# A change to a kernel

A Trainium2 kernel in raw Bass. Each change is traced through the code before it is run; then its result is given, and at the end why.

## The inputs

From the reference program:

~~~python
kernel_name = 'mk_seq_preln_d1_jaxref_r8_38cda3'
_drawn_inputs = setup_inputs
def setup_inputs(seed: int=0):
    np.random.seed(seed)
    _w = jnp.asarray
    def _L0_attn_setup():
        import jax, jax.numpy as jnp
        import numpy as np
        HEADS, D_MODEL, D_V = (16, 128, 64)
        D_K = D_MODEL // HEADS
        key = jax.random.key(seed)
        k1, k2, k3, k4, k5 = jax.random.split(key, 5)
        B, T = (2, 256)
        s = 1.0 / np.sqrt(D_MODEL)
        return {'x': jax.random.normal(k1, (B, T, D_MODEL), dtype=jnp.float32), 'Wq': jax.random.normal(k2, (D_MODEL, HEADS * D_K), dtype=jnp.float32) * s, 'Wk': jax.random.normal(k3, (D_MODEL, HEADS * D_K), dtype=jnp.float32) * s, 'Wv': jax.random.normal(k4, (D_MODEL, HEADS * D_V), dtype=jnp.float32) * s, 'Wo': jax.random.normal(k5, (HEADS * D_V, D_MODEL), dtype=jnp.float32) * (1.0 / np.sqrt(HEADS * D_V))}
    _L0_attn_in = _L0_attn_setup()
    def _L0_ffn_setup():
        import jax, jax.numpy as jnp
        import numpy as np
        NUM_EXPERTS = 8
        EXPERT_CAPACITY = 2.0
        key = jax.random.key(seed)
        k1, k2, k3, k4 = jax.random.split(key, 4)
        B, T, C, H, E = (4, 512, 128, 512, NUM_EXPERTS)
        x = jax.random.normal(k1, (B, T, C), jnp.float32)
        gate_w = jax.random.normal(k2, (C, E), jnp.float32) * 0.02
        w1 = jax.random.normal(k3, (E, C, H), jnp.float32) * 0.02
        w2 = jax.random.normal(k4, (E, H, C), jnp.float32) * 0.02
        return {'x': x, 'gate_w': gate_w, 'w1': w1, 'w2': w2}
    _L0_ffn_in = _L0_ffn_setup()
    _d = {'L0_attn_x': _L0_attn_in['x'], 'L0_attn_Wq': _L0_attn_in['Wq'], 'L0_attn_Wk': _L0_attn_in['Wk'], 'L0_attn_Wv': _L0_attn_in['Wv'], 'L0_attn_Wo': _L0_attn_in['Wo'], 'L0_ffn_gate_w': _L0_ffn_in['gate_w'], 'L0_ffn_w1': _L0_ffn_in['w1'], 'L0_ffn_w2': _L0_ffn_in['w2']}
    _x0 = _d['L0_attn_x']
    _d['L0_attn_x'] = jax.random.normal(jax.random.fold_in(jax.random.key(seed), 1), (16, 256, 128), dtype=_x0.dtype)
    del _x0
    return _d
def setup_inputs(seed=0):
    import zlib
    import numpy as np
    out = dict(_drawn_inputs(seed))
    spreads = {}
    factors = {'L0_ffn_gate_w': 5.358, 'L0_ffn_w1': 4.79, 'L0_ffn_w2': 4.711}
    for name, (base, spread) in spreads.items():
        noise = np.random.default_rng([zlib.crc32(name.encode()), seed]).standard_normal(out[name].shape)
        drawn = base * np.exp(spread * noise) if base else spread * noise
        out[name] = jnp.asarray(drawn.astype(out[name].dtype))
    for name, factor in factors.items():
        out[name] = (out[name] * factor).astype(out[name].dtype)
    return out
~~~

## The kernel

This version passes the check below. Parts that the changes do not touch are left out, as marked.

~~~python
import numpy as np
import concourse.bass as bass
from concourse import mybir
from contextlib import ExitStack
F32 = mybir.dt.float32
F32R = mybir.dt.float32r
BF16 = mybir.dt.bfloat16
ALU = mybir.AluOpType
ACT = mybir.ActivationFunctionType
AX = mybir.AxisListType
P = 128
B, T, D = 16, 256, 128
TB = T // P
H, DK, DV = 16, 8, 64
HG = 4
G = H // HG
ROWS = P // HG
UNITS = B * G
E, FF = 8, 512
CAP = 2 * T // E
HC = FF // P
EPS = 1e-5
MASKED = -1e30
RING = 2
def has(index, n):
    return not isinstance(index, int) or 0 <= index < n
def await_count(engine, sem, count):
    if not isinstance(count, int) or count > 0:
        engine.wait_ge(sem, count)
def bcast(ap, axis, n):
    ap = ap.unsqueeze(axis)
    shape = list(ap.shape)
    shape[axis] = n
    return ap.broadcast_to(shape)
def f32(ap):
    return ap.bitcast(F32)
def block_kernel(nc, x, w_q, w_k, w_v, w_o, gate_w, w1, w2, out):
    x_tiles = x.rearrange("b (t p) d -> p (b t) d", p=P)
    out_tiles = out.rearrange("b (t p) d -> p (b t) d", p=P)
    with ExitStack() as ctx:
        def sb(name, shape, dt=F32, scope=ctx):
            return scope.enter_context(nc.sbuf_tensor(name, shape, dt))
        def sem(name, scope=ctx):
            return scope.enter_context(nc.semaphore(name))
# ... lines 45 to 47 left out
        gate_logit = sb("gate_logit", [P, B * TB, E])
        ident = sb("ident", [P, P])
        w1_raw = sb("w1_raw", [P, E, FF])
        w2_sb = sb("w2_sb", [P, E, HC, D])
        experts_loaded = sem("experts_loaded")
        attention(nc, x_tiles, w_q, w_k, w_v, w_o, gate_w, w1, w2,
                  x_all, xg_hi, xg_lo, gate_logit, ident, w1_raw, w2_sb, experts_loaded)
        experts(nc, out_tiles, x_all, xg_hi, xg_lo, gate_logit, ident, w1_raw, w2_sb,
                experts_loaded)
def attention(nc, x_tiles, w_q, w_k, w_v, w_o, gate_w, w1, w2,
              x_all, xg_hi, xg_lo, gate_logit, ident, w1_raw, w2_sb, experts_loaded):
    with ExitStack() as ctx:
        def sb(name, shape, dt=F32):
            return ctx.enter_context(nc.sbuf_tensor(name, shape, dt))
        def ps(name, shape):
            return ctx.enter_context(nc.psum_tensor(name, shape, F32))
        def sem(name):
            return ctx.enter_context(nc.semaphore(name))
        wqk_raw = sb("wqk_raw", [P, 2, H * DK])
        wv_raw = sb("wv_raw", [P, H * DV])
        wqk_hi = sb("wqk_hi", [P, 2, H, 4, DK], F32R)
        wqk_lo = sb("wqk_lo", [P, 2, H, 4, DK], F32R)
        wv_hi = sb("wv_hi", [P, H * DV], F32R)
        wv_lo = sb("wv_lo", [P, H * DV], F32R)
        wo_sb = sb("wo_sb", [P, H * DV // P, D])
        gate_sb = sb("gate_sb", [P, E])
        ident_bf = sb("ident_bf", [P, P], BF16)
        causal = sb("causal", [P, P], BF16)
        neg_half = sb("neg_half", [P, TB])
        eps_sb = sb("eps_sb", [P, TB])
        low_row = sb("low_row", [P, 2, HG, 4, DK])
        low_diag = sb("low_diag", [P, 2, P])
        minus_low = sb("minus_low", [P, 2])
        holds_wait = sb("holds_wait", [P, 1])
        bn6 = sb("bn6", [P, TB, 6])
        mv1 = sb("mv1", [P, TB, 2])
        var1 = sb("var1", [P, TB])
        rstd1 = sb("rstd1", [P, TB])
# ... lines 86 to 89 left out
        rstd2 = sb("rstd2", [P, TB])
        xn2 = sb("xn2", [P, TB, D])
        xn2T = sb("xn2T", [P, T])
        xT_hi = [sb(f"xT_hi{r}", [P, T], F32R) for r in range(RING)]
        xT_lo = [sb(f"xT_lo{r}", [P, T], F32R) for r in range(RING)]
        v_sb = [sb(f"v_sb{r}", [P, TB, H * DV]) for r in range(RING)]
        ctxT = [sb(f"ctxT{r}", [P, H * DV // P, T]) for r in range(RING)]
        qk_hi = [sb(f"qk_hi{r}", [P, 2, T], F32R) for r in range(RING)]
        qT = [sb(f"qT{r}", [P, T], F32R) for r in range(RING)]
        k_diag = [sb(f"k_diag{r}", [P, HG, T], F32R) for r in range(RING)]
        neg_max = sb("neg_max", [P, RING, 2, HG])
        sums = sb("sums", [P, RING, 2, HG])
        inv = sb("inv", [P, RING, 2, HG])
        prob = [sb(f"prob{r}", [P, HG * 3 * P]) for r in range(RING)]
        probn = [sb(f"probn{r}", [P, HG * 3 * P]) for r in range(RING)]
        probT = [sb(f"probT{r}", [P, HG * 3 * P]) for r in range(RING)]
        s0_ps = ps("s0_ps", [P, HG, P])
        s1_ps = ps("s1_ps", [P, HG, T])
        t_ps = [ps(f"t_ps{r}", [P, 512]) for r in range(RING)]
        ctx_ps = ps("ctx_ps", [P, 2, T])
        misc_ps = [ps(f"misc_ps{r}", [P, 512]) for r in range(RING)]
        x_loaded = [sem(f"x_loaded{i}") for i in range(4)]
        wqk_loaded = sem("wqk_loaded")
        wv_loaded = sem("wv_loaded")
        wo_loaded = sem("wo_loaded")
        consts = sem("consts")
        consts2 = sem("consts2")
        low_rows = sem("low_rows")
        low_diags = sem("low_diags")
        lows_ready = sem("lows_ready")
        diag_zero = sem("diag_zero")
        w_hi = sem("w_hi")
        w_lo = sem("w_lo")
        bn1_done = sem("bn1_done")
        stats1 = sem("stats1")
        var1_done = sem("var1_done")
        rstd1_done = sem("rstd1_done")
        xn1_ready = sem("xn1_ready")
        xT_done = sem("xT_done")
        xT_hi_done = sem("xT_hi_done")
        xT_ready = sem("xT_ready")
        qk_done = sem("qk_done")
        qk_hi_done = sem("qk_hi_done")
        qk_ready = sem("qk_ready")
        v_done = sem("v_done")
        v_ready = sem("v_ready")
        s0_done = sem("s0_done")
        s1_done = sem("s1_done")
        max0 = sem("max0")
        max1 = sem("max1")
        exp0 = sem("exp0")
        exp1 = sem("exp1")
        inv0 = sem("inv0")
        inv1 = sem("inv1")
# ... lines 144 to 162 left out
        XPART = B // 4
        def batches(engine, batch):
            for b in range(-2, 4):
                batch(b, b % 2)
            with engine.Fori(2, (B - 2) // 2) as pair:
                for k in range(2):
                    batch(pair * 2 + k, k)
            for b in range(B - 2, B + 3):
                batch(b, b % 2)
        block = ctx.enter_context(nc.Block())
        @block.sync
        def _(sp):
            sp.dma_start(x_all[:, 0:XPART * TB, :], x_tiles[:, 0:XPART * TB, :]).then_inc(x_loaded[0], 16)
            sp.dma_start(wqk_raw[:, 0, :], w_q).then_inc(wqk_loaded, 16)
            sp.dma_start(wqk_raw[:, 1, :], w_k).then_inc(wqk_loaded, 16)
            sp.dma_start(wv_raw[:, :], w_v).then_inc(wv_loaded, 16)
            sp.dma_start(wo_sb[:, :, :], w_o.rearrange("(c p) n -> p c n", p=P)).then_inc(wo_loaded, 16)
            sp.dma_start(gate_sb[:, :], gate_w).then_inc(wo_loaded, 16)
            for i in range(1, 4):
                part = slice(i * XPART * TB, (i + 1) * XPART * TB)
                sp.dma_start(x_all[:, part, :], x_tiles[:, part, :]).then_inc(x_loaded[i], 16)
            sp.dma_start(w1_raw[:, :, :], w1.rearrange("e c h -> c e h")).then_inc(experts_loaded, 16)
            sp.dma_start(w2_sb[:, :, :, :], w2.rearrange("e (k p) c -> p e k c", p=P)).then_inc(experts_loaded, 16)
        @block.gpsimd
        def _(pool):
            nc.gpsimd.memset(ident[:, :], 0.0).then_inc(consts, 1)
            nc.gpsimd.memset(ident_bf[:, :], 0.0).then_inc(consts, 1)
            nc.gpsimd.memset(causal[:, :], 0.0).then_inc(consts, 1)
            nc.gpsimd.memset(neg_half[:, :], -0.5)
            nc.gpsimd.memset(eps_sb[:, :], EPS).then_inc(consts, 1)
            pool.wait_ge(consts, 4)
            for m in (ident, ident_bf):
                nc.gpsimd.affine_select(out=m[:, :], in_=m[:, :], compare_op=ALU.not_equal, fill=1.0, base=0,
                                        pattern=[[-1, P]], channel_multiplier=1).then_inc(consts2, 1)
            nc.gpsimd.affine_select(out=causal[:, :], in_=causal[:, :], compare_op=ALU.is_ge, fill=MASKED,
                                    base=0, pattern=[[-1, P]], channel_multiplier=1).then_inc(consts2, 1)
            def batch(b, par):
                for j in range(G):
                    u, r = b * G + j, j % RING
                    if has(u, UNITS):
                        pool.wait_ge(inv0, u + 1)
                        await_count(pool, t_done, (u - 1) * 3)
                        nc.gpsimd.tensor_tensor(
                            probn[r][:, 0:HG * P].rearrange("p (i k) -> p i k", i=HG),
                            prob[r][:, 0:HG * P].rearrange("p (i k) -> p i k", i=HG),
                            bcast(inv[:, r, 0, :], 2, P), ALU.mult).then_inc(normed, 1)
                    if j == 3 and has(b + 2, B):
                        pool.wait_ge(stats1, b + 3)
                        nc.gpsimd.tensor_tensor(var1[:, :], mv1[:, :, 1], eps_sb[:, :], ALU.add).then_inc(var1_done, 1)
                        pool.wait_ge(var1_done, b + 3)
                        nc.gpsimd.tensor_tensor(rstd1[:, :], var1[:, :], neg_half[:, :], ALU.pow).then_inc(rstd1_done, 1)
                    if j == 0 and has(b - 2, B):
                        pool.wait_ge(stats2, b - 1)
                        nc.gpsimd.tensor_tensor(var2[:, :], mv2[:, :, 1], eps_sb[:, :], ALU.add).then_inc(var2_done, 1)
                        pool.wait_ge(var2_done, b - 1)
                        nc.gpsimd.tensor_tensor(rstd2[:, :], var2[:, :], neg_half[:, :], ALU.pow).then_inc(rstd2_done, 1)
                    if has(u, UNITS):
                        pool.wait_ge(inv1, u + 1)
                        nc.gpsimd.tensor_tensor(
                            probn[r][:, HG * P:].rearrange("p (i k) -> p i k", i=HG),
                            prob[r][:, HG * P:].rearrange("p (i k) -> p i k", i=HG),
                            bcast(inv[:, r, 1, :], 2, T), ALU.mult).then_inc(normed, 1)
            batches(pool, batch)
        @block.scalar
        def _(act):
            act.wait_ge(wqk_loaded, 32)
            for w in range(2):
                nc.scalar.activation(wqk_hi[:, w, :, :, :],
                                     bcast(wqk_raw[:, w, :].rearrange("p (h d) -> p h d", h=H), 2, 4),
                                     ACT.Copy, scale=(DK ** -0.5 if w == 0 else 1.0)).then_inc(w_hi, 1)
            act.wait_ge(wv_loaded, 16)
            nc.scalar.activation(wv_hi[:, :], wv_raw[:, :], ACT.Copy).then_inc(w_hi, 1)
            def exps(r, block_, scores, keys, first, done):
                for i in range(HG):
                    last = nc.scalar.activation(
                        prob[r][:, first + i * keys:first + (i + 1) * keys], scores[:, i, :], ACT.Exp,
                        bias=neg_max[:, r, block_, i:i + 1], accum_out=sums[:, r, block_, i:i + 1])
                last.then_inc(done, 1)
            def batch(b, par):
                for j in range(G):
                    u = b * G + j
                    r1, r2, rm = (j + 1) % RING, j % RING, (j + 1) % RING
                    if has(u + 2, UNITS):
                        act.wait_ge(qk_done, u + 3)
                        await_count(act, qk_ready, u + 1)
                        nc.scalar.activation(qk_hi[r2][:, :, :],
                                             misc_ps[(3 * j) % 2][:, :].rearrange("p (a t) -> p a t", a=2),
                                             ACT.Copy).then_inc(qk_hi_done, 1)
                    if has(u + 1, UNITS):
                        act.wait_ge(max0, u + 2)
                        await_count(act, normed, u * 2)
                        exps(r1, 0, s0_ps, P, 0, exp0)
                    if has(u - 1, UNITS):
                        act.wait_ge(t_done, (u - 1) * 3 + 1)
                        await_count(act, ctx_done, u - 2)
                        nc.scalar.activation(probT[rm][:, 0:512], t_ps[rm][:, :], ACT.Copy).then_inc(t_act, 1)
                    if j == 1 and has(b + 1, B):
                        act.wait_ge(xT_done, b + 2)
                        nc.scalar.activation(xT_hi[1 - par][:, :], misc_ps[(3 * j + 1) % 2][:, 0:T],
                                             ACT.Copy).then_inc(xT_hi_done, 1)
                    if has(u + 2, UNITS):
                        w, q = u + 2, (j + 2) % G
                        vb = par if j < 2 else 1 - par
                        act.wait_ge(v_done, w + 1)
                        await_count(act, ctx_done, w - q - G)
                        nc.scalar.activation(v_sb[vb][:, q % 2, (q // 2) * 512:(q // 2 + 1) * 512],
                                             misc_ps[(3 * j) % 2][:, :], ACT.Copy).then_inc(v_ready, 1)
                    if has(u + 1, UNITS):
                        act.wait_ge(max1, u + 2)
                        exps(r1, 1, s1_ps, T, HG * P, exp1)
                    if has(u - 1, UNITS):
                        act.wait_ge(t_done, (u - 1) * 3 + 2)
                        nc.scalar.activation(probT[rm][:, 512:1024], t_ps[1 - rm][:, :], ACT.Copy).then_inc(t_act, 1)
                    if j == 2 and has(b - 2, B):
                        act.wait_ge(xn2_ready, b - 1)
                        nc.scalar.activation(xg_hi[:, bass.ds((b - 2) * TB, TB), :], xn2[:, :, :],
                                             ACT.Copy).then_inc(xg_hi_done, 1)
            batches(act, batch)
        @block.vector
        def _(dve):
            nc.vector.memset(low_row[:, :, :, :, :], 0.0).then_inc(low_rows, 1)
            dve.wait_ge(low_rows, 1)
            nc.vector.memset(low_row[:, 0, :, 2:4, :], -1.0)
            nc.vector.memset(low_row[:, 1, :, 1, :], -1.0)
            nc.vector.memset(low_row[:, 1, :, 3, :], -1.0).then_inc(low_rows, 1)
            dve.wait_ge(low_rows, 2)
            dve.wait_ge(consts2, 3)
            nc.vector.tensor_tensor(low_diag[:, :, :], low_row[:, :, :, :, :].rearrange("p a i r d -> p a (i r d)"),
                                    bcast(ident[:, :], 1, 2), ALU.mult).then_inc(low_diags, 1)
            dve.wait_ge(low_diags, 1)
            nc.vector.tensor_reduce(out=minus_low[:, :], in_=low_diag[:, :, :], axis=AX.X,
                                    op=ALU.add).then_inc(lows_ready, 1)
            for r in range(RING):
                nc.vector.memset(f32(k_diag[r][:, :, :]), 0.0).then_inc(diag_zero, 1)
            dve.wait_ge(lows_ready, 1)
            dve.wait_ge(diag_zero, RING)
            dve.wait_ge(w_hi, 2)
            nc.vector.scalar_tensor_tensor(
                out=wqk_lo[:, 0, :, 0, :],
                in0=wqk_raw[:, 0, :].rearrange("p (h d) -> p h d", h=H), scalar=DK ** -0.5,
                in1=f32(wqk_hi[:, 0, :, 0, :]), op0=ALU.mult, op1=ALU.subtract).then_inc(w_lo, 1)
            nc.vector.tensor_tensor(wqk_lo[:, 1, :, 0, :], wqk_raw[:, 1, :].rearrange("p (h d) -> p h d", h=H),
                                    f32(wqk_hi[:, 1, :, 0, :]), ALU.subtract).then_inc(w_lo, 1)
            dve.wait_ge(w_lo, 2)
            for w in range(2):
                nc.vector.tensor_copy(wqk_lo[:, w, :, 1:4, :], bcast(f32(wqk_lo[:, w, :, 0, :]), 2, 3)).then_inc(w_lo, 1)
            dve.wait_ge(w_hi, 3)
            nc.vector.tensor_tensor(wv_lo[:, :], wv_raw[:, :], f32(wv_hi[:, :]), ALU.subtract).then_inc(w_lo, 1)
            def norm_stats(src, bn, mv, bn_done, bn_count, stats_done):
                nc.vector.memset(holds_wait[:, :], 0.0)
                for tb in range(TB):
                    last = nc.vector.bn_stats(bn[:, tb, :], src(tb))
                last.then_inc(bn_done, 1)
                dve.wait_ge(bn_done, bn_count)
                nc.vector.memset(holds_wait[:, :], 0.0)
                for tb in range(TB):
                    last = nc.vector.bn_aggr(mv[:, tb, :], bn[:, tb, :])
                last.then_inc(stats_done, 1)
            def norm(dst, src, mv, rstd, done):
                for tb in range(TB):
                    last = nc.vector.tensor_scalar(dst[:, tb, :], src(tb), mv[:, tb, 0:1], rstd[:, tb:tb + 1],
                                                   ALU.subtract, ALU.mult)
                last.then_inc(done, 1)
            def batch(b, par):
                for j in range(G):
                    u = b * G + j
                    r1, r2, rm = (j + 1) % RING, j % RING, (j + 1) % RING
                    if has(u + 1, UNITS):
                        dve.wait_ge(s1_done, u + 2)
                        nc.vector.tensor_reduce(out=neg_max[:, r1, 1, :], in_=s1_ps[:, :, :], axis=AX.X,
                                                op=ALU.max, negate=True).then_inc(max1, 1)
                    if has(u + 2, UNITS):
                        w = u + 2
                        qk_ps = misc_ps[(3 * j) % 2][:, :].rearrange("p (a t) -> p a t", a=2)
                        dve.wait_ge(qk_hi_done, w + 1)
                        await_count(dve, s1_done, w - 1)
                        nc.vector.scalar_tensor_tensor(out=qT[r2][:, :], in0=f32(qk_hi[r2][:, 0, :]),
                                                       scalar=minus_low[:, 0:1], in1=qk_ps[:, 0, :],
                                                       op0=ALU.mult, op1=ALU.add)
                        for i in range(HG):
                            rows = slice(i * ROWS, (i + 1) * ROWS)
                            last = nc.vector.scalar_tensor_tensor(
                                out=k_diag[r2][rows, i, :], in0=f32(qk_hi[r2][rows, 1, :]),
                                scalar=minus_low[rows, 1:2], in1=qk_ps[rows, 1, :], op0=ALU.mult, op1=ALU.add)
                        last.then_inc(qk_ready, 1)
                    extra = misc_ps[(3 * j + 1) % 2]
                    if j == 0 and has(b - 3, B):
                        dve.wait_ge(gate_done, b - 2)
                        nc.vector.tensor_copy(gate_logit[:, bass.ds((b - 3) * TB, TB), :],
                                              extra[:, 0:TB * E].rearrange("p (t e) -> p t e", t=TB)).then_inc(gate_ready, 1)
                    if j == 1 and has(b + 1, B):
                        dve.wait_ge(xT_hi_done, b + 2)
                        nc.vector.tensor_tensor(xT_lo[1 - par][:, :], extra[:, 0:T], f32(xT_hi[1 - par][:, :]),
                                                ALU.subtract).then_inc(xT_ready, 1)
# ... lines 357 to 360 left out
                    if j == 3 and has(b - 1, B):
                        tiles = bass.ds((b - 1) * TB, TB)
                        dve.wait_ge(wo_done, b)
                        nc.vector.tensor_tensor(x_all[:, tiles, :], extra[:, 0:T].rearrange("p (t d) -> p t d", t=TB),
                                                x_all[:, tiles, :], ALU.add).then_inc(x1_ready, 1)
                    if has(u + 1, UNITS):
                        dve.wait_ge(exp0, u + 2)
                        nc.vector.reciprocal(inv[:, r1, 0, :], sums[:, r1, 0, :]).then_inc(inv0, 1)
                    if has(u - 2, UNITS):
                        cb = par if j >= 2 else 1 - par
                        g = (j - 2) % G
# ... lines 372 to 378 left out
                    if j == 1 and has(b - 2, B):
# ... lines 380 to 382 left out
                        norm(xn2, lambda tb: x_all[:, (b - 2) * TB + tb, :], mv2, rstd2, xn2_ready)
                    if has(u + 2, UNITS):
                        dve.wait_ge(s0_done, u + 3)
                        nc.vector.tensor_reduce(out=neg_max[:, r2, 0, :], in_=s0_ps[:, :, :], axis=AX.X,
                                                op=ALU.max, negate=True).then_inc(max0, 1)
                    if j == 2 and has(b - 2, B):
                        dve.wait_ge(xg_hi_done, b - 1)
# ... lines 390 to 399 left out
                    if j == 3 and has(b - 1, B):
                        dve.wait_ge(x1_ready, b)
                        await_count(dve, rstd2_done, b - 1)
                        norm_stats(lambda tb: x_all[:, (b - 1) * TB + tb, :], bn6b, mv2, bn2_done, b, stats2)
                    if has(u - 1, UNITS):
                        dve.wait_ge(t_done, (u - 1) * 3 + 3)
                        await_count(dve, ctx_done, u - 2)
                        nc.vector.tensor_copy(probT[rm][:, 1024:1536], t_ps[rm][:, :]).then_inc(t_dve, 1)
                    if has(u + 1, UNITS):
                        dve.wait_ge(exp1, u + 2)
                        nc.vector.reciprocal(inv[:, r1, 1, :], sums[:, r1, 1, :]).then_inc(inv1, 1)
            batches(dve, batch)
        @block.tensor
        def _(pe):
            pe.wait_ge(consts2, 3)
            pe.wait_ge(w_hi, 3)
            pe.wait_ge(w_lo, 5)
            pe.wait_ge(wo_loaded, 32)
            def split_product(out_, w_h, w_l, x_h, x_l):
                nc.tensor.matmul(out_, w_h, x_h, start=True, stop=False)
                nc.tensor.matmul(out_, w_h, x_l, start=False, stop=False)
                return nc.tensor.matmul(out_, w_l, x_h, start=False, stop=True)
            def wo_product(to, context, tb):
                chunks = H * DV // P
                for c in range(chunks):
                    last = nc.tensor.matmul(to[:, tb * D:(tb + 1) * D], context[:, c, tb * P:(tb + 1) * P],
                                            wo_sb[:, c, :], start=(c == 0), stop=(c == chunks - 1))
                return last
            def batch(b, par):
                for j in range(G):
                    u = b * G + j
                    r1, r2, rm = (j + 1) % RING, j % RING, (j + 1) % RING
                    if has(u + 1, UNITS):
                        pe.wait_ge(qk_ready, u + 2)
                        await_count(pe, exp1, u + 1)
                        for i in (0, 2):
                            nc.tensor.matmul(s1_ps[:, i:i + 2, :], qT[r1][:, P:T], k_diag[r1][:, i:i + 2, :],
                                             start=True, stop=False)
                            last = nc.tensor.matmul(s1_ps[:, i:i + 2, P:T], ident_bf[:, :], bcast(causal[:, :], 1, 2),
                                                    start=False, stop=True)
                        last.then_inc(s1_done, 1)
                    if j == 3 and has(b - 1, B):
                        wo_product(misc_ps[(3 * j + 1) % 2], ctxT[1 - par], 1).then_inc(wo_done, 1)
                    if has(u - 1, UNITS):
                        w = u - 1
                        pe.wait_ge(normed, w * 2 + 2)
                        q0 = probn[rm][:, 0:HG * P].rearrange("p (i k) -> p i k", i=HG)
                        q1 = probn[rm][:, HG * P:].rearrange("p (i k) -> p i k", i=HG)
                        for f in range(2):
                            await_count(pe, *((t_act, w * 2) if f == 0 else (t_dve, w)))
                            t = t_ps[rm if f == 0 else 1 - rm][:, :].rearrange("p (i q) -> p i q", i=2)
                            for i in range(2):
                                nc.tensor.transpose(t[:, i, 0:P], q0[:, 2 * f + i, :], ident[:, :])
                                last = nc.tensor.transpose(t[:, i, P:T], q1[:, 2 * f + i, 0:P], ident[:, :])
                            last.then_inc(t_done, 1)
                    if has(u - 2, UNITS):
                        w, g = u - 2, (j - 2) % G
                        vb = par if j >= 2 else 1 - par
# ... lines 458 to 460 left out
                        await_count(pe, ctx_ready, w)
                        pt = probT[r2]
                        for pair in range(2):
                            for kb in range(TB):
                                for half in range(2):
                                    i = 2 * pair + half
                                    h = g * HG + i
                                    rhs = (pt[:, i * T:(i + 1) * T] if kb == 0 else
                                           pt[:, HG * T + i * P:HG * T + (i + 1) * P])
                                    last = nc.tensor.matmul(ctx_ps[half * DV:(half + 1) * DV, pair, kb * P:T],
                                                            v_sb[vb][:, kb, h * DV:(h + 1) * DV], rhs,
                                                            start=(kb == 0), stop=(kb == 1))
                        last.then_inc(ctx_done, 1)
                    if has(u + 2, UNITS):
                        w, q = u + 2, (j + 2) % G
                        xb = par if j < 2 else 1 - par
                        pe.wait_ge(qk_ready, w + 1)
                        toks = slice((q % 2) * P, (q % 2 + 1) * P)
                        cols = slice((q // 2) * 512, (q // 2 + 1) * 512)
                        split_product(misc_ps[(3 * j) % 2][:, :], xT_hi[xb][:, toks], xT_lo[xb][:, toks],
                                      wv_hi[:, cols], wv_lo[:, cols]).then_inc(v_done, 1)
                    if has(u - 1, UNITS):
                        w = u - 1
                        pe.wait_ge(t_act, w * 2 + 1)
                        t = t_ps[rm][:, :].rearrange("p (i q) -> p i q", i=HG)
                        for i in range(HG):
                            last = nc.tensor.transpose(t[:, i, :], q1[:, i, P:T], ident[:, :])
                        last.then_inc(t_done, 1)
                    if has(u + 2, UNITS):
                        pe.wait_ge(qk_ready, u + 3)
                        await_count(pe, exp0, u + 2)
                        nc.tensor.matmul(s0_ps[:, :, :], qT[r2][:, 0:P], k_diag[r2][:, :, 0:P], start=True, stop=False)
                        nc.tensor.matmul(s0_ps[:, :, :], ident_bf[:, :], bcast(causal[:, :], 1, HG),
                                         start=False, stop=True).then_inc(s0_done, 1)
                    if has(u + 3, UNITS):
                        w, g = u + 3, (j + 3) % G
                        xb = par if j < 1 else 1 - par
                        heads = slice(g * HG, (g + 1) * HG)
                        qk_ps = misc_ps[(3 * j + 1) % 2]
                        pe.wait_ge(xT_ready, b + 1 if j < 1 else b + 2)
                        await_count(pe, *[(gate_ready, b - 2), (xT_ready, b + 2 if has(b + 1, B) else B), (x2T_ready, b - 1),
                                          (x1_ready, b)][j])
                        for a in range(2):
                            last = split_product(qk_ps[:, a * T:(a + 1) * T],
                                                 wqk_hi[:, a, heads, :, :].rearrange("p h r d -> p (h r d)"),
                                                 wqk_lo[:, a, heads, :, :].rearrange("p h r d -> p (h r d)"),
                                                 xT_hi[xb][:, :], xT_lo[xb][:, :])
                        last.then_inc(qk_done, 1)
                    extra = misc_ps[(3 * j + 2) % 2]
                    if has(u + 2, UNITS):
                        pe.wait_ge(v_ready, u + 3)
                    if j == 0 and has(b + 1, B):
                        pe.wait_ge(xn1_ready, b + 2)
                        for tb in range(TB):
                            last = nc.tensor.transpose(extra[:, tb * P:(tb + 1) * P], xn1[:, tb, :], ident[:, :])
                        last.then_inc(xT_done, 1)
                    if j == 1 and has(b - 2, B):
                        pe.wait_ge(xn2_ready, b - 1)
                        await_count(pe, gate_ready, b - 2)
                        for tb in range(TB):
                            last = nc.tensor.transpose(extra[:, tb * P:(tb + 1) * P], xn2[:, tb, :], ident[:, :])
                        last.then_inc(x2T_done, 1)
                    if j == 2 and has(b - 1, B):
# ... lines 524 to 526 left out
                    if j == 3 and has(b - 2, B):
                        pe.wait_ge(x2T_ready, b - 1)
                        for tb in range(TB):
                            last = nc.tensor.matmul(extra[:, tb * E:(tb + 1) * E], xn2T[:, tb * P:(tb + 1) * P],
                                                    gate_sb[:, :], start=True, stop=True)
                        last.then_inc(gate_done, 1)
            batches(pe, batch)
def experts(nc, out_tiles, x_all, xg_hi, xg_lo, gate_logit, ident, w1_raw, w2_sb, experts_loaded):
    with ExitStack() as ctx:
        def sb(name, shape, dt=F32):
            return ctx.enter_context(nc.sbuf_tensor(name, shape, dt))
        def ps(name, shape):
            return ctx.enter_context(nc.psum_tensor(name, shape, F32))
        def sem(name):
            return ctx.enter_context(nc.semaphore(name))
        TILES = B * TB
        EP = E // 2
        QB = 4
        STEPS = range(-4, B + 6)
# ... lines 546 to 600 left out
        def _(sp):
            with sp.Fori(0, B) as b:
                sp.wait_ge(out_ready, b + 1)
                sp.dma_start(out_tiles[:, bass.ds(b * TB, TB), :], x_all[:, bass.ds(b * TB, TB), :]).then_inc(stored, 16)
            sp.wait_ge(stored, 16 * B)
        @block.gpsimd
        def _(pool):
            nc.gpsimd.iota(slot_no[:, :], pattern=[[1, CAP]], base=1, channel_multiplier=0,
                           allow_small_or_imprecise_dtypes=True).then_inc(numbered, 1)
            nc.gpsimd.memset(zeros[:, :], 0.0).then_inc(numbered, 1)
        @block.scalar
        def _(act):
            act.wait_ge(route, 2)
            nc.scalar.activation(weight[:, :, :], shifted[:, :, :], ACT.Exp).then_inc(weight_done, 1)
            act.wait_ge(experts_loaded, 32)
            nc.scalar.activation(w1_hi[:, :, :], w1_raw[:, :, :], ACT.Copy).then_inc(w1_hi_done, 1)
            for n in STEPS:
                b = n + 4
                if has(b, B):
                    act.wait_ge(pick_done, b + 1)
                    await_count(act, h_done, (b // QB - 1) * 16)
                    nc.scalar.activation(xin_hi[b // QB % RING][:, :, b % QB, :], pick_hi_ps[:, :, :],
                                         ACT.Copy).then_inc(xin_hi_ready, 1)
                if has(n, B):
                    await_count(act, y_done, n - 1)
                    for k in range(4):
                        act.wait_ge(h_done, 4 * n + k + 1)
                        nc.scalar.activation(hT[n % RING][:, k // 2, 2 * (k % 2):2 * (k % 2) + 2, :],
                                             h_ps[k % 2][:, :, :], ACT.Gelu).then_inc(h_ready, 1)
                b = n - 5
                if has(b, B):
                    act.wait_ge(putT_done, b + 1)
                    await_count(act, out_done, b - 1)
                    nc.scalar.activation(putT[b % RING][:, :, :], putT_ps[:, :, :], ACT.Copy).then_inc(putT_ready, 1)
        @block.vector
        def _(dve):
            nc.vector.tensor_reduce(out=neg_top[:, :], in_=gate_logit[:, :, :], axis=AX.X, op=ALU.max,
                                    negate=True).then_inc(route, 1)
            dve.wait_ge(route, 1)
            nc.vector.tensor_tensor(shifted[:, :, :], gate_logit[:, :, :], bcast(neg_top[:, :], 2, E),
                                    ALU.add).then_inc(route, 1)
            dve.wait_ge(weight_done, 1)
            nc.vector.tensor_reduce(out=total[:, :], in_=weight[:, :, :], axis=AX.X, op=ALU.add).then_inc(route, 1)
            dve.wait_ge(route, 3)
            nc.vector.reciprocal(inv_total[:, :], total[:, :]).then_inc(route, 1)
# ... lines 646 to 653 left out
            for k in range(CAP // 8):
                dve.wait_ge(rounds, 2 * k + 1)
                nc.vector.max(out=top8[:, k, :], in_=left[:, :]).then_inc(rounds, 1)
                dve.wait_ge(rounds, 2 * k + 2)
                nc.vector.match_replace(out=left[:, :], in_to_replace=top8[:, k, :], in_values=left[:, :],
# ... lines 659 to 662 left out
            dve.wait_ge(numbered, 2)
            nc.vector.tensor_tensor_scan(running[:, :], taken[:, :], zeros[:, :], 0.0, ALU.add, ALU.add).then_inc(slots_done, 1)
            dve.wait_ge(slots_done, 2)
            nc.vector.tensor_tensor(slot_of[:, :], running[:, :], taken[:, :], ALU.mult).then_inc(slots_done, 1)
            dve.wait_ge(slotT_done, 1)
            nc.vector.tensor_copy(slotT[:, :, :, :].rearrange("p t b e -> p t (b e)"),
                                  h_ps[1][:, 0, :].rearrange("p (t n) -> p t n", t=TB)).then_inc(slotT_ready, 1)
            dve.wait_ge(slotT_ready, 1)
            def picks(b):
                if has(b, B):
                    await_count(dve, pick_done, b - 1)
                    for tb in range(TB):
                        last = nc.vector.tensor_tensor(
                            pick[b % RING][:, tb, :].rearrange("p (e s) -> p e s", e=E),
                            bcast(slot_no[:, :], 1, E), bcast(slotT[:, tb, b, :], 2, CAP), ALU.is_equal)
                    last.then_inc(pick_ready, 1)
            picks(0)
            for n in STEPS:
# ... lines 681 to 706 left out
                if has(b, B):
                    dve.wait_ge(out_done, b + 1)
                    nc.vector.tensor_tensor(x_all[:, b * TB:(b + 1) * TB, :], out_ps[:, :, :],
                                            x_all[:, b * TB:(b + 1) * TB, :], ALU.add).then_inc(out_ready, 1)
        @block.tensor
        def _(pe):
# ... lines 713 to 782 left out
INPUTS = ["L0_attn_x", "L0_attn_Wq", "L0_attn_Wk", "L0_attn_Wv", "L0_attn_Wo",
          "L0_ffn_gate_w", "L0_ffn_w1", "L0_ffn_w2"]
def kernel(**inputs):
# ... lines 786 to 789 left out
    for name in INPUTS:
        a = np.ascontiguousarray(inputs[name])
        arrays[f"in_{name}"] = a
        aps.append(nc.dram_tensor(f"in_{name}", a.shape, mybir.dt.from_np(a.dtype), kind="ExternalInput").ap())
    result = nc.dram_tensor("out_0", [B, T, D], F32, kind="ExternalOutput").ap()
# ... lines 795 to 798 left out
~~~

## The check

Each version is built for the chip and then run in the instruction-level simulator with its race detector on. The run must end, and the outputs must be finite and agree with the reference within bounds. A version can fail by a data race, a semaphore race, a deadlock, NaN or inf, wrong values, a read of memory that it has not written, or a refusal by the build. The simulator fills memory that was never written with NaN and refuses most reads of bytes that still belong to an earlier tile.

## Change 1, to the kernel above

~~~diff
--- before.py
+++ after.py
@@ -73,6 +73,7 @@
         gate_sb = sb("gate_sb", [P, E])
         ident_bf = sb("ident_bf", [P, P], BF16)
         causal = sb("causal", [P, P], BF16)
+        own_block = sb("own_block", [P, HG])
         neg_half = sb("neg_half", [P, TB])
         eps_sb = sb("eps_sb", [P, TB])
         low_row = sb("low_row", [P, 2, HG, 4, DK])
@@ -96,6 +97,7 @@
         ctxT = [sb(f"ctxT{r}", [P, H * DV // P, T]) for r in range(RING)]
         qk_hi = [sb(f"qk_hi{r}", [P, 2, T], F32R) for r in range(RING)]
         qT = [sb(f"qT{r}", [P, T], F32R) for r in range(RING)]
+        kT = [sb(f"kT{r}", [P, T], F32R) for r in range(RING)]
         k_diag = [sb(f"k_diag{r}", [P, HG, T], F32R) for r in range(RING)]
         neg_max = sb("neg_max", [P, RING, 2, HG])
         sums = sb("sums", [P, RING, 2, HG])
@@ -117,7 +119,6 @@
         low_rows = sem("low_rows")
         low_diags = sem("low_diags")
         lows_ready = sem("lows_ready")
-        diag_zero = sem("diag_zero")
         w_hi = sem("w_hi")
         w_lo = sem("w_lo")
         bn1_done = sem("bn1_done")
@@ -131,6 +132,7 @@
         qk_done = sem("qk_done")
         qk_hi_done = sem("qk_hi_done")
         qk_ready = sem("qk_ready")
+        k_ready = sem("k_ready")
         v_done = sem("v_done")
         v_ready = sem("v_ready")
         s0_done = sem("s0_done")
@@ -189,13 +191,18 @@
             nc.gpsimd.memset(ident_bf[:, :], 0.0).then_inc(consts, 1)
             nc.gpsimd.memset(causal[:, :], 0.0).then_inc(consts, 1)
             nc.gpsimd.memset(neg_half[:, :], -0.5)
+            nc.gpsimd.memset(own_block[:, :], 0.0)
             nc.gpsimd.memset(eps_sb[:, :], EPS).then_inc(consts, 1)
             pool.wait_ge(consts, 4)
+            for i in range(HG):
+                last = nc.gpsimd.memset(own_block[i * ROWS:(i + 1) * ROWS, i:i + 1], 1.0)
+            last.then_inc(consts2, 1)
             for m in (ident, ident_bf):
                 nc.gpsimd.affine_select(out=m[:, :], in_=m[:, :], compare_op=ALU.not_equal, fill=1.0, base=0,
                                         pattern=[[-1, P]], channel_multiplier=1).then_inc(consts2, 1)
             nc.gpsimd.affine_select(out=causal[:, :], in_=causal[:, :], compare_op=ALU.is_ge, fill=MASKED,
                                     base=0, pattern=[[-1, P]], channel_multiplier=1).then_inc(consts2, 1)
+            pool.wait_ge(consts2, 4)
             def batch(b, par):
                 for j in range(G):
                     u, r = b * G + j, j % RING
@@ -206,6 +213,11 @@
                             probn[r][:, 0:HG * P].rearrange("p (i k) -> p i k", i=HG),
                             prob[r][:, 0:HG * P].rearrange("p (i k) -> p i k", i=HG),
                             bcast(inv[:, r, 0, :], 2, P), ALU.mult).then_inc(normed, 1)
+                    if has(u + 2, UNITS):
+                        pool.wait_ge(qk_ready, u + 3)
+                        await_count(pool, s1_done, u + 1)
+                        nc.gpsimd.tensor_tensor(k_diag[r][:, :, :], bcast(f32(kT[r][:, :]), 1, HG),
+                                                bcast(own_block[:, :], 2, T), ALU.mult).then_inc(k_ready, 1)
                     if j == 3 and has(b + 2, B):
                         pool.wait_ge(stats1, b + 3)
                         nc.gpsimd.tensor_tensor(var1[:, :], mv1[:, :, 1], eps_sb[:, :], ALU.add).then_inc(var1_done, 1)
@@ -260,6 +272,9 @@
                         act.wait_ge(xT_done, b + 2)
                         nc.scalar.activation(xT_hi[1 - par][:, :], misc_ps[(3 * j + 1) % 2][:, 0:T],
                                              ACT.Copy).then_inc(xT_hi_done, 1)
+                    if has(u + 1, UNITS):
+                        act.wait_ge(max1, u + 2)
+                        exps(r1, 1, s1_ps, T, HG * P, exp1)
                     if has(u + 2, UNITS):
                         w, q = u + 2, (j + 2) % G
                         vb = par if j < 2 else 1 - par
@@ -267,9 +282,6 @@
                         await_count(act, ctx_done, w - q - G)
                         nc.scalar.activation(v_sb[vb][:, q % 2, (q // 2) * 512:(q // 2 + 1) * 512],
                                              misc_ps[(3 * j) % 2][:, :], ACT.Copy).then_inc(v_ready, 1)
-                    if has(u + 1, UNITS):
-                        act.wait_ge(max1, u + 2)
-                        exps(r1, 1, s1_ps, T, HG * P, exp1)
                     if has(u - 1, UNITS):
                         act.wait_ge(t_done, (u - 1) * 3 + 2)
                         nc.scalar.activation(probT[rm][:, 512:1024], t_ps[1 - rm][:, :], ACT.Copy).then_inc(t_act, 1)
@@ -286,16 +298,13 @@
             nc.vector.memset(low_row[:, 1, :, 1, :], -1.0)
             nc.vector.memset(low_row[:, 1, :, 3, :], -1.0).then_inc(low_rows, 1)
             dve.wait_ge(low_rows, 2)
-            dve.wait_ge(consts2, 3)
+            dve.wait_ge(consts2, 4)
             nc.vector.tensor_tensor(low_diag[:, :, :], low_row[:, :, :, :, :].rearrange("p a i r d -> p a (i r d)"),
                                     bcast(ident[:, :], 1, 2), ALU.mult).then_inc(low_diags, 1)
             dve.wait_ge(low_diags, 1)
             nc.vector.tensor_reduce(out=minus_low[:, :], in_=low_diag[:, :, :], axis=AX.X,
                                     op=ALU.add).then_inc(lows_ready, 1)
-            for r in range(RING):
-                nc.vector.memset(f32(k_diag[r][:, :, :]), 0.0).then_inc(diag_zero, 1)
             dve.wait_ge(lows_ready, 1)
-            dve.wait_ge(diag_zero, RING)
             dve.wait_ge(w_hi, 2)
             nc.vector.scalar_tensor_tensor(
                 out=wqk_lo[:, 0, :, 0, :],
@@ -327,24 +336,22 @@
                 for j in range(G):
                     u = b * G + j
                     r1, r2, rm = (j + 1) % RING, j % RING, (j + 1) % RING
-                    if has(u + 1, UNITS):
-                        dve.wait_ge(s1_done, u + 2)
-                        nc.vector.tensor_reduce(out=neg_max[:, r1, 1, :], in_=s1_ps[:, :, :], axis=AX.X,
-                                                op=ALU.max, negate=True).then_inc(max1, 1)
                     if has(u + 2, UNITS):
                         w = u + 2
                         qk_ps = misc_ps[(3 * j) % 2][:, :].rearrange("p (a t) -> p a t", a=2)
                         dve.wait_ge(qk_hi_done, w + 1)
                         await_count(dve, s1_done, w - 1)
+                        await_count(dve, k_ready, w - 1)
                         nc.vector.scalar_tensor_tensor(out=qT[r2][:, :], in0=f32(qk_hi[r2][:, 0, :]),
                                                        scalar=minus_low[:, 0:1], in1=qk_ps[:, 0, :],
                                                        op0=ALU.mult, op1=ALU.add)
-                        for i in range(HG):
-                            rows = slice(i * ROWS, (i + 1) * ROWS)
-                            last = nc.vector.scalar_tensor_tensor(
-                                out=k_diag[r2][rows, i, :], in0=f32(qk_hi[r2][rows, 1, :]),
-                                scalar=minus_low[rows, 1:2], in1=qk_ps[rows, 1, :], op0=ALU.mult, op1=ALU.add)
-                        last.then_inc(qk_ready, 1)
+                        nc.vector.scalar_tensor_tensor(out=kT[r2][:, :], in0=f32(qk_hi[r2][:, 1, :]),
+                                                       scalar=minus_low[:, 1:2], in1=qk_ps[:, 1, :],
+                                                       op0=ALU.mult, op1=ALU.add).then_inc(qk_ready, 1)
+                    if has(u + 1, UNITS):
+                        dve.wait_ge(s1_done, u + 2)
+                        nc.vector.tensor_reduce(out=neg_max[:, r1, 1, :], in_=s1_ps[:, :, :], axis=AX.X,
+                                                op=ALU.max, negate=True).then_inc(max1, 1)
                     extra = misc_ps[(3 * j + 1) % 2]
                     if j == 0 and has(b - 3, B):
                         dve.wait_ge(gate_done, b - 2)
@@ -411,7 +418,7 @@
             batches(dve, batch)
         @block.tensor
         def _(pe):
-            pe.wait_ge(consts2, 3)
+            pe.wait_ge(consts2, 4)
             pe.wait_ge(w_hi, 3)
             pe.wait_ge(w_lo, 5)
             pe.wait_ge(wo_loaded, 32)
@@ -430,7 +437,7 @@
                     u = b * G + j
                     r1, r2, rm = (j + 1) % RING, j % RING, (j + 1) % RING
                     if has(u + 1, UNITS):
-                        pe.wait_ge(qk_ready, u + 2)
+                        pe.wait_ge(k_ready, u + 2)
                         await_count(pe, exp1, u + 1)
                         for i in (0, 2):
                             nc.tensor.matmul(s1_ps[:, i:i + 2, :], qT[r1][:, P:T], k_diag[r1][:, i:i + 2, :],
@@ -487,7 +494,7 @@
                             last = nc.tensor.transpose(t[:, i, :], q1[:, i, P:T], ident[:, :])
                         last.then_inc(t_done, 1)
                     if has(u + 2, UNITS):
-                        pe.wait_ge(qk_ready, u + 3)
+                        pe.wait_ge(k_ready, u + 3)
                         await_count(pe, exp0, u + 2)
                         nc.tensor.matmul(s0_ps[:, :, :], qT[r2][:, 0:P], k_diag[r2][:, :, 0:P], start=True, stop=False)
                         nc.tensor.matmul(s0_ps[:, :, :], ident_bf[:, :], bcast(causal[:, :], 1, HG),
~~~

### Trace

1. Hunks, in order.
- `own_block` [P,4] fp32 and `kT[r]` [P,256] F32R are added, about 2 KiB per partition; `diag_zero` goes, `k_ready` comes.
- Pool setup: a zero memset of `own_block`, four memsets of 1.0 on 32-row blocks, one more `consts2` increment, `pool.wait_ge(consts2, 4)`.
- Pool loop: a new product writes all of `k_diag[r]` from `kT[r]` and `own_block`; waits `qk_ready`, `s1_done`; increments `k_ready`.
- ACT: the `exp1` block moves ahead of the `v_sb` copy.
- DVE setup: `consts2` 3→4; the `k_diag` memsets and the `diag_zero` wait go.
- DVE loop: the `max1` reduce moves behind the qT block; new wait `k_ready >= w-1`; one instruction writes `kT[r2]`.
- PE: `consts2` 3→4; s1 and s0 wait on `k_ready` instead of `qk_ready`.

2. `consts2`: one increment from the last memset, two from ident and ident_bf, one from causal, total 4. All three waiters ask for 4, the full total, so no partial count meets them.

3. `own_block`. The zero memset carries no increment; the following `eps_sb` memset increments `consts`, and the wait for 4 precedes the 1.0 memsets. The Trainium skill, GPSIMD Engine Reference, says that each core starts the next instruction as soon as it finishes its share of the one before, and warns that consecutive Pool instructions are no barrier between cores. Both memsets cover 128 partitions, so each core finishes its zero rows before its `eps_sb` rows. The 1.0 memsets: i=0..3 start at partitions 0, 32, 64, 96, on cores 0-1, 2-3, 4-5, 6-7, and only i=3 increments. Does anything cover i=0..2? The later `affine_select` instructions run on all eight cores after them, and `pool.wait_ge(consts2, 4)` includes those. That line closes it.

4. Pool product values. Output [128,4,256]; element (p,i,t) = kT[p,t]·own_block[p,i], which is kT on rows 32i..32i+31 and zero elsewhere: the earlier layout. All operands are in SBUF. Every byte is rewritten per unit, so the dropped memsets leave nothing unwritten. `kT[r2]` is written whole by DVE before `qk_ready`. The output is typed F32R; the Trainium skill does not say whether GpSimd may write float32r from a compute instruction. This remains an open build risk.

5. Slots and counts. At Pool step u the unit is w=u+2, slot j%2 = w%2, equal to DVE's r2.
- u=-2: waits `qk_ready>=1`, `s1_done` count -1 skipped, `k_ready`→1.
- u=-1: `qk_ready>=2`, →2.
- u=0: `qk_ready>=3`, `s1_done>=1`: s1 of unit 0 has read `k_diag[0]`, and s0 of unit 0 is an earlier matmul. →3.
- u=61: `qk_ready>=64`, `s1_done>=62`, →64.
PE s0 of unit u+2 waits u+3, s1 of unit u+1 waits u+2; both equal unit+1. `k_ready>=w+1` implies `qk_ready>=w+1`, so `qT` stays covered as it was. DVE's overwrite of `kT[w%2]` waits `k_ready>=w-1`, the product of unit w-2. Closed.

6. Cycle search. PE step u: s1(u+1) needs Pool step u-1's product; s0(u+2) needs Pool step u's. That product follows probn0(u), which needs `inv0>=u+1` (DVE step u-1) and `t_done>=3(u-1)` (PE step u-1), then `qk_ready>=u+3` from the head of DVE step u. That head needs `qk_hi_done>=u+3` (head of ACT step u, from `qk_done` of PE step u-1), `s1_done>=u+1`, `k_ready>=u+1` (Pool step u-2). Pool step u-1's last item needs `inv1>=u`, DVE step u-2's tail. All point backwards.
ACT's moved `exp1(u+1)` needs `max1>=u+2`: DVE step u after the qT block, needing s1(u+1) at the head of PE step u, which waits `exp1>=u+1` from ACT step u-1. The copy now follows and needs `v_done>=u+3` from mid PE step u; PE waits for that copy's `v_ready` only at the step's end. Mid PE step u needs `normed>=2u` (Pool step u-1) and `t_act`, from ACT ahead of the exps. No cycle forms.

7. Waits that go with the moved `max1` reduce. It writes `neg_max[:, r1, 1, :]` for unit u+1, last read by exp1(u-1); `s1_done>=u+2` follows PE's `exp1>=u+1`. The qT block no longer sits behind `s1_done>=u+2`; it keeps its own `s1_done>=w-1`, which covers the readers of unit w-2 in `qT[r2]`. Both hold.

8. Waits that go with the moved exp1. It writes `prob[r1][:, 512:]`, read by probn1(u-1); `await_count(act, normed, u * 2)` earlier in the same step covers it. It writes `sums[:, r1, 1]`, read by the reciprocal for unit u-1 at the tail of DVE step u-2; `normed>=2u` follows `inv1>=u`. It reads `s1_ps`, two banks; DVE's read is done by `max1`, and PE's next write waits `exp1`.

9. What leaned on the order v copy then exp1? Before, `exp1>=u+2` came behind the copy of unit u+2 out of `misc_ps[(3j)%2]`, the bank j%2. Next writers of that bank: in PE step u, `extra = misc_ps[(3j+2)%2]`, behind `pe.wait_ge(v_ready, u + 3)`; in step u+1, `qk_ps = misc_ps[(3(j+1)+1)%2]`, the same bank, later in PE order than that wait. In step u+1 with j=3, `wo_product` writes `misc_ps[0]` near the head: the bank of step j=2's copy, again behind step u's `v_ready` wait. Readers of `v_sb` are the ctx matmuls of batch units four or more steps later, behind that wait too. DVE reads bank (3j+1)%2 in step u; ACT's copy reads the other one. DVE's read of bank j%2 as `qk_ps` ends before `qk_ready`, which `pe.wait_ge(qk_ready, w + 1)` takes before the v product. Lines 357-360, 372-378, 458-460 and 524-526 are left out and are not judged.

10. What leaned on PE's s0 wait on `qk_ready>=u+3`? It is still present before the v product, and `k_ready` implies it. ACT's `await_count(act, qk_ready, u + 1)` guards `qk_hi[r2]`; the increment rides on the second of two DVE readers, and the PSUM page of the Trainium skill gives VectorE a strict FIFO queue.

11. Neighbours on DVE. The `kT` instruction has all operands from partition 0 and one PSUM tensor input. The following reduce reads `s1_ps`, a different tensor, after its wait. In setup, `lows_ready` and `w_hi` waits remain.

12. Semaphore steps. `k_ready` has one incrementer in order. Pool cannot pass count u+3 before `s1_done>=u+2`, which follows PE's s0 wait; every waited value is reached by single increments.

13. Weighing. No certain fault appears: counts agree, no cycle forms, and values match the earlier layout. The possible faults are a build refusal of the float32r write from GpSimd, and the race detector not crediting the uncounted `own_block` memsets. The riskiest new access is Pool's rewrite of `k_diag[r]` under PE's reads, closed by `await_count(pool, s1_done, u + 1)`. The forecast is a pass.

Verdict before the run: it passes the check (chance of passing: 76 in 100).

### Result

The version failed with a data race.

~~~text
RaceCondition: Serialization hazard (Pool instruction with Q7 core 0 writing SBUF partitions 32-47 then Pool instruction with Q7 core 2 writing SBUF partitions 32-47): the earlier instruction is Pool instruction #12 and engine Pool is only synchronized with Pool instructions through #10 when the current instruction issues; two Q7 cores both reading, or both writing, the same 16 SBUF partitions at the same time can corrupt data and hang the Pool engine (seen on trn2 hardware). Make the Pool engine wait for the earlier instruction's completion before it issues the current one.
Earlier instruction:
I-73 :  PL Memset out=[dt.float32@own_block_set+129:[[4, 32], [1, 1]]] mode=Const constant=1065353216 
Current instruction:
I-76 :  PL TensorScalarAffineSelect out=[dt.float32@ident_set:[[128, 128], [1, 128]]] in=[R[Pool_val_1065353216_77], dt.float32@ident_set:[[128, 128], [1, 128]]] base=0 pattern=[[-1, 128]] channel_multiplier=1 compare_op=AluOpType.not_equal fill_value=nan  update:S[consts2]++1
~~~

## Trying a fix

The message pairs Pool instruction #12, I-73, the 1.0 memset of `own_block` at `+129` (row 32, column 1, so i=1), with I-76, the first `affine_select`, on `ident`. Q7 cores are counted from an operand's start partition, so core 0 writes partitions 32-47 in I-73, while core 2 writes them in I-76. Step 3 put that memset on cores 2-3. `pool.wait_ge(consts, 4)` covers Pool only through #10, the `eps_sb` memset; the four memsets are #11 to #14. The added loop stands before the selects without a wait; i=2 and i=3 have the same slip. A repair must make Pool wait for the loop before any 128-partition instruction. Moving the loop behind the selects would only reverse the pair. The last memset already increments `consts2`, so a wait for 1 suffices.

~~~diff
--- before.py
+++ after.py
@@ -198,4 +198,5 @@
                 last = nc.gpsimd.memset(own_block[i * ROWS:(i + 1) * ROWS, i:i + 1], 1.0)
             last.then_inc(consts2, 1)
+            pool.wait_ge(consts2, 1)
             for m in (ident, ident_bf):
                 nc.gpsimd.affine_select(out=m[:, :], in_=m[:, :], compare_op=ALU.not_equal, fill=1.0, base=0,
~~~

At the new wait, only the i=3 memset can have raised `consts2`, and the four memsets run in order on the same two cores, so its completion covers all four. The later increments are issued after the wait, and the total stays 4. The zero memset is already covered by the wait on `consts`. No cycle arises, since Pool waits on its own earlier work. The remaining risk is a fault in the loop hidden by this early stop, such as the float32r product or a left-out line. Chance of passing: 85 in 100.

The patched version passed the check.

The run confirms that `pool.wait_ge(consts2, 1)` cures the race and that the counts still end; the patched version was not run on a chip. It gives up only the overlap of the memsets with the selects during setup, and keeps the whole change. The cause's "A repair must make Pool wait for the loop" is too strong: with the block memsets on another engine, Pool would have no part-range write to wait for.

## Why change 1 failed

The rule comes from the message: two Q7 cores must not both read, or both write, the same 16 SBUF partitions at once, even in different tensors. The Trainium skill, GPSIMD Engine Reference, warns that Pool order is no barrier between cores. Before the change, the Pool instructions ahead of the selects spanned all 128 partitions and were covered by the `consts` wait. The message reports corruption and hangs on trn2 hardware; this kernel on a chip: not run.

The trace in hindsight. Step 3 went wrong. It placed the memsets "on cores 0-1, 2-3, 4-5, 6-7", taking the native mapping to hold for an instruction that starts at partition 32. It then closed with "The later `affine_select` instructions run on all eight cores after them", treating those selects as cover, when they are the unsynchronised neighbours. Only accesses to `own_block` itself were checked. The printed code shows these memsets as the only printed Pool instructions that slice the partition axis. Step 13 listed "the uncounted `own_block` memsets" as a possible fault, but for the wrong reason, since completion of the i=3 memset covers the earlier three, and named the `k_diag[r]` rewrite as riskiest. Its other risk, the float32r write from GpSimd, stands in the patched version, which was built and passed. The counts in steps 2 and 5 recount correctly. Step 9 misstates a distance without harm: it puts the readers of `v_sb` "four or more steps later", but the copy for q = 1 is made in step 4b-1 and the ctx matmuls of unit 4b read it in step 4b+2, three steps later; they are still behind the `v_ready` wait. Step 12 is loose too: `s1_done>=u+2` is raised by s1(u+1) at the head of PE step u, so it follows the s0 wait of unit u+1, for `k_ready>=u+2`, and comes before the s0 wait for `k_ready>=u+3`. That is harmless, since Pool raises `k_ready` in order, and the patched run met no semaphore race.

To carry over. When a change adds a GpSimd instruction on a partition range that starts above partition 0, compare it with the Pool instructions before and after it, whatever tensors they use, and count the Q7 cores from each operand's start partition. Where two different cores would both read, or both write, the same 16 partitions, check that Pool waits for the earlier instruction's completion before it issues the later one. The core that serves such a range need not be the native one.
